# A change to a kernel

A Trainium2 kernel in raw Bass. Each change is traced through the code before it is run; then its result is given, and at the end why.

## The inputs

The reference program's inputs, by name, type and shape:

~~~text
x: float32 [3125, 256]
src: int32 [53125]
dst: int32 [53125]
L0_gnn_w: float32 [1]
L0_gnn_W1: float32 [64, 256]
L0_gnn_W2: float32 [32, 64]
L0_gnn_W3: float32 [256, 32]
L0_mix_Wq: float32 [256, 256]
L0_mix_Wkv: float32 [512, 256]
L0_mix_Wproj: float32 [256, 256]
L0_mix_bproj: float32 [256]
L0_ffn_router_w: float32 [8, 256]
L0_ffn_w1: float32 [8, 256, 256]
L0_ffn_b1: float32 [8, 256]
L0_ffn_w2: float32 [8, 256, 256]
L0_ffn_b2: float32 [8, 256]
~~~

## The kernel

This version passes the check below. Parts that the changes do not touch are left out, as marked.

~~~python
from contextlib import ExitStack
import concourse.bass as bass
import concourse.mybir as mybir
from concourse.alu_op_type import AluOpType as ALU
F32, F16, BF16 = mybir.dt.float32, mybir.dt.float16, mybir.dt.bfloat16
F32R = mybir.dt.float32r
I32, U32 = mybir.dt.int32, mybir.dt.uint32
ACT = mybir.ActivationFunctionType
AX_X = mybir.AxisListType.X
N, D = 3125, 256
NE = 53125
TP = 125
NT = N // TP
J = 5
G = NT // J
EC = NE // TP
P = 128
H1, H2 = 64, 32
NX = 8
HD = 32
NH = D // HD
EPS = 1e-5
MAGIC = 12582912.0
CB = 2 * TP
# ... lines 25 to 32 left out
NBLK = len(BLOCKS)
# ... lines 34 to 37 left out
CAP = N + P + 3
NULLS = MC - -(-N // P)
RR = NX * CAP + NULLS * P
NOWHERE = 4096.0
CTX0 = 128
assert NG == NB * TP and GT * W == TP and NE % TP == 0
def build(nc, a, out):
    ztab = nc.dram_tensor("ztab", (N, 3 * H1), BF16, kind="Internal").ap()
    codes = nc.dram_tensor("codes", (NE, 1), F32, kind="Internal").ap()
    xs = nc.dram_tensor("xs", (2 * RR, ROW), F32, kind="Internal").ap()
    with ExitStack() as ctx:
        def sb(name, shape, dt=F32):
            return ctx.enter_context(nc.sbuf_tensor(name, shape, dt))
        def sem(name):
            return ctx.enter_context(nc.semaphore(name))
        bank = [ctx.enter_context(nc.psum_tensor(f"bank{i}", [P, 512], F32)) for i in range(8)]
        agg = bank[0:3]
        lg_ps = bank[3]
        m0, m1, h0, h1 = bank[4:8]
# ... lines 57 to 62 stand in the diff
        class Region:
            def __init__(self, name, words):
                self.t, self.at, self.words = sb(name, [P, words]), 0, words
            def restart(self, at=0):
                self.at = at
                return self
            def take(self, rows, n, dt=F32):
                words = n if dt in (F32, I32) else (n + 1) // 2
                v = self.t[0:rows, self.at:self.at + words]
                self.at += words
                assert self.at <= self.words
                return v if dt == F32 else v.bitcast(dt)[:, 0:n]
        rows = sb("rows", [TP, NT, ROW])
        xb = rows[:, :, 0:D]
        r = Region("region_z", NT * H1 + NT * 3 * H1 // 2)
        z = r.take(TP, NT * H1).rearrange("p (t h) -> p t h", t=NT)
        zparts = r.take(TP, NT * 3 * H1, BF16).rearrange("p (t s h) -> p t s h", t=NT, s=3)
        r.restart()
        h2T = r.take(H2, N)
        r = Region("region_q", NT * 2 * TP)
        qp_all = r.take(P, NT * 2 * TP).rearrange("p (t n) -> p t n", t=NT)
        r = Region("region_a", GT * (KW + P) + 2 * NT * P + 2)
        koh = r.take(P, 2 * GT * KW, BF16).rearrange("p (s c n) -> p s c n", s=2, c=GT)
# ... lines 86 to 92 stand in the diff
        tkT = r.take(P, 4 * J * TP).rearrange("p (s k n) -> p s k n", s=2, k=2)
        xT = r.take(P, 2 * D).rearrange("p (s d) -> p s d", s=2)
        hT = r.take(P, 2 * D).rearrange("p (s d) -> p s d", s=2)
        ys = r.take(P, 4 * D).rearrange("p (s d) -> p s d", s=4)
        xch = r.take(P, XB * ROW).rearrange("p (s d) -> p s d", s=XB)
        to_row = r.take(P, NCH, I32)
        past = r.take(1, 2 * MC * NX).rearrange("p (r c x) -> p r c x", r=2, c=MC)
        upto = r.take(1, 2 * NX * NX).rearrange("p (r x y) -> p r x y", r=2, x=NX)
        r.restart()
        spill_rows = r.take(TP, 3 * H1, BF16).rearrange("p (s h) -> p s h", s=3)
        spill_l = r.take(TP, TP, BF16)
        spill_t = r.take(TP, NT + 1, BF16)[:, 0:NT]
        spill_dst = r.take(TP, 1, I32)
        spill_rhs = r.take(TP, N + 1, BF16)[:, 0:N]
        WROW = 4 * D + 2
        r = Region("region_w", NX * WROW)
        src = r.take(TP, EC, I32)
        gid = r.take(TP, EC)
        rnd = r.take(TP, EC)
        code = r.take(TP, EC)
        diag = r.take(TP, TP)
# ... lines 114 to 129 stand in the diff
        dst_rows = r.take(TP, NB * EC, I32).rearrange("p (b n) -> p b n", b=NB)
        value = r.take(TP, NB * P).rearrange("p (b n) -> p b n", b=NB)
        inside = r.take(TP, NB * P, F16).rearrange("p (b n) -> p b n", b=NB)
        keyf = r.take(P, NG)
        r.restart()
        b2rows = r.take(2 * 32 + 1, NX * D)
        b2part = r.take(2 * 32 + 1, NX * D, BF16)
        r.restart()
        wc = r.take(P, 3 * WROW).rearrange("p (s f) -> p s f", s=3)
        b2c = r.take(P, 3 * D, BF16).rearrange("p (s f) -> p s f", s=3)
        dst = sb("dst", [TP, EC], I32)
        tile_of = sb("tile_of", [TP, EC])
        local = sb("local", [TP, EC])
        wq = sb("wq", [P, 2, D])
        wkv = sb("wkv", [P, 2, 2 * D])
        wp = sb("wp", [P, 2, D])
        w1g = sb("w1g", [P, 2, H1])
        w2g = sb("w2g", [2 * H1, H2])
        w3g = sb("w3g", [H2, D])
# ... lines 149 to 165 left out
        before = sb("before", [TP, TP], BF16)
# ... lines 167 to 172 left out
        chunk_of = sb("chunk_of", [1, MC])
        chunk_row = sb("chunk_row", [1, 2, MC])
        stats = sb("stats", [TP, NT, 6])
        mv = sb("mv", [TP, NT, 2])
        std = sb("std", [TP, NT])
        rstd = sb("rstd", [TP, NT])
        shift = sb("shift", [TP, NT])
        ahead = sb("ahead", [TP, NB])
        row_f = sb("row_f", [TP, NB])
        row_i = sb("row_i", [TP, NB], I32)
        start_f = sb("start_f", [TP, NB])
        start_i = sb("start_i", [TP, NB], I32)
        held = sb("held", [TP, 1])
        unheld = sb("unheld", [P, 1])
        spill = sb("spill", [P, 1], I32)
        keys = sb("keys", [P, NG, 2], BF16)
        locs = sb("locs", [P, NG, 2], BF16)
        zr = sb("zr", [TP, J, H1])
        mout = sb("mout", [P, 2, D])
# ... lines 192 to 198 stand in the diff
        mv2 = sb("mv2", [TP, 2, J, 2])
        std2 = sb("std2", [TP, 2, J])
        rstd2 = sb("rstd2", [TP, 2, J])
        shift2 = sb("shift2", [TP, 2, J])
        lg = sb("lg", [TP, J, NX])
        top = sb("top", [TP, J, NX])
        top_at = sb("top_at", [TP, J, NX], U32)
        top_atf = sb("top_atf", [TP, J, 2])
        ex = sb("ex", [TP, J])
        exs = sb("exs", [TP, J])
        oh = sb("oh", [TP, J, 2, NX], BF16)
        ohs = sb("ohs", [TP, 2, NX])
        cum = sb("cum", [TP, 2 * NX], BF16)
        place = sb("place", [TP, J, 2 * NX])
        slot_f = sb("slot_f", [TP, J, 2])
        slot_i = sb("slot_i", [TP, NT, 2], I32)
        held_of = sb("held_of", [1, 2, NX])
        nch = sb("nch", [1, 2, NX])
        ends = sb("ends", [1, 2, NX])
# ... lines 218 to 225 left out
        x_in = [sem(f"x_in{g}") for g in range(G)]
        pool_set, pool_step, iotas_set, eps_set, dve_step, act_step = map(sem, (
            "pool_set", "pool_step", "iotas_set", "eps_set", "dve_step", "act_step"))
        stats_done, std_done, shift_done, xn_done, xn_added, bp_added = map(sem, (
            "stats_done", "std_done", "shift_done", "xn_done", "xn_added", "bp_added"))
        t1_ready, t1_copied, zq_ready, z_copied, q_read, kv_ready, k_read, v_read = map(sem, (
            "t1_ready", "t1_copied", "zq_ready", "z_copied", "q_read", "kv_ready", "k_read", "v_read"))
        k_done, qp_done, ctx_used, ctx_ready, ctx_masked, mout_ready, mout_done = map(sem, (
            "k_done", "qp_done", "ctx_used", "ctx_ready", "ctx_masked", "mout_ready", "mout_done"))
        zstep, zparts_done, ztab_stored = map(sem, ("zstep", "zparts_done", "ztab_stored"))
# ... lines 236 to 239 left out
        value_done, held_done, held_ready, turned, keys_done, spill_known = map(sem, (
            "value_done", "held_done", "held_ready", "turned", "keys_done", "spill_known"))
        pad_zeroed, wident_done, koh_done, loh_done, chunk_ready, adj_done = map(sem, (
            "pad_zeroed", "wident_done", "koh_done", "loh_done", "chunk_ready", "adj_done"))
        turned_in = [sem(f"turned_in{s}") for s in range(2)]
        summed, agg_ready = map(sem, ("summed", "agg_ready"))
        den_ready, den_inv, widened, den_spread, qn_done, mix_ready, mix_added = map(sem, (
            "den_ready", "den_inv", "widened", "den_spread", "qn_done", "mix_ready", "mix_added"))
# ... lines 248 to 250 left out
        w_in, b2_in, b2_step, b2_done, rows_set, null_set, nulls_stored = map(sem, (
            "w_in", "b2_in", "b2_step", "b2_done", "rows_set", "null_set", "nulls_stored"))
# ... lines 253 to 276 left out
        def store_pad(eng, r2, e):
            at = eng.value_load(pad_of[0:1, r2 * NX + e:r2 * NX + e + 1], min_val=0, max_val=2 * RR - P)
            eng.dma_start(xs[bass.ds(at, P), :], null[:]).then_inc(pads_stored[r2], 16)
        block = ctx.enter_context(nc.Block())
        @block.sync
        def _(sp):
            def load_x(g):
                tiles = a["x"].rearrange("(g t p) d -> g p t d", p=TP, g=G)[g]
                sp.dma_start(xb[0:112, g * J:(g + 1) * J, :], tiles[0:112]).then_inc(x_in[g], 16)
                sp.dma_start(xb[112:TP, g * J:(g + 1) * J, :], tiles[112:TP]).then_inc(x_in[g], 16)
            load_x(0)
            sp.dma_start(src, a["src"].rearrange("(p c) -> p c", p=TP)).then_inc(edges_in, 16)
            sp.dma_start(dst[:], a["dst"].rearrange("(p c) -> p c", p=TP)).then_inc(edges_in, 16)
            sp.dma_start(w1g[:], a["W1T"].rearrange("(k p) h -> p k h", p=P)).then_inc(z_in, 16)
            sp.dma_start(wq[:], a["WqT"].rearrange("(k p) h -> p k h", p=P)).then_inc(q_in, 16)
            sp.dma_start(wkv[:], a["WkvT"].rearrange("(k p) h -> p k h", p=P)).then_inc(kv_in, 16)
            for g in range(1, G):
                load_x(g)
            sp.dma_start(wself[:], a["w"].rearrange("(a b) -> a b", a=1).to_broadcast([TP, 1])).then_inc(gnn_in, 16)
            sp.dma_start(w2g[0:H1, :], a["W2T"]).then_inc(gnn_in, 16)
            sp.dma_start(w2g[H1:2 * H1, :], a["W2T"]).then_inc(gnn_in, 16)
            sp.dma_start(w3g[:], a["W3T"]).then_inc(gnn_in, 16)
            sp.dma_start(bp[:], a["bp"].rearrange("(a d) -> a d", a=1).to_broadcast([TP, D])).then_inc(mix_in, 16)
            sp.dma_start(wp[:], a["WpT"].rearrange("(k p) h -> p k h", p=P)).then_inc(mix_in, 16)
            sp.wait_ge(codes_done, 1)
            sp.dma_start(codes.rearrange("(p c) a -> p (c a)", p=TP), code).then_inc(codes_stored, 16)
            sp.dma_start(rw[:], a["rT"].rearrange("(k p) h -> p k h", p=P)).then_inc(ffn_in, 16)
            sp.wait_ge(null_set, 1)
            for r2 in range(2):
# ... lines 306 to 319 stand in the diff
                                 ).then_inc(w_in, 16)
            sp.dma_start(w_all[:, :, 4 * D:WROW], a["b1T"].rearrange("p (e k) -> p e k", e=NX)).then_inc(w_in, 16)
            sp.wait_ge(b2_step, 1)
# ... lines 323 to 333 stand in the diff
                             ).then_inc(x2_stored[g % 3], 16)
            def load_chunk(c):
                at = sp.value_load(row_of[0:1, c:c + 1], min_val=0, max_val=2 * RR - P)
                if c >= XB:
                    sp.wait_ge(ys_done, c - XB + 1)
                sp.dma_start(xch[:, c % XB, :], xs[bass.ds(at, P), :]).then_inc(xch_in[c % XB], 16)
            sp.wait_ge(rows_known, 1)
            for e in range(NX // 2):
                store_pad(sp, 0, e)
            sp.wait_ge(table_done, 1)
            sp.wait_ge(nulls_stored, 32)
            sp.wait_ge(pads_stored[0], NX * 16)
            sp.wait_ge(sent[0], NT * 16)
            for c in range(NCH):
                if c == MC:
                    sp.wait_ge(pads_stored[1], NX * 16)
                    sp.wait_ge(sent[1], NT * 16)
                load_chunk(c)
                if XB <= c < XB + NX:
# ... lines 353 to 356 left out
        def _(pool):
# ... lines 358 to 367 left out
            nc.gpsimd.memset(b2all[:], 0.0).then_inc(rows_set, 1)
            nc.gpsimd.memset(rows[:, :, D:ROW], 0.0).then_inc(rows_set, 1)
            pool.wait_ge(pool_step, 2)
            nc.gpsimd.affine_select(out=ident[:], in_=ident[:], compare_op=ALU.not_equal, fill=1.0, base=0,
                                    pattern=[[-1, P]], channel_multiplier=1).then_inc(pool_set, 1)
            nc.gpsimd.iota(group_of[:], [[TP, NB]], base=0, channel_multiplier=1,
                           allow_small_or_imprecise_dtypes=True)
            nc.gpsimd.iota(group_dst[:], [[TP * W, NB]], base=0, channel_multiplier=W,
                           allow_small_or_imprecise_dtypes=True)
            nc.gpsimd.iota(iota16[:], [[1, P]], base=0, channel_multiplier=0,
                           allow_small_or_imprecise_dtypes=True)
            nc.gpsimd.iota(iota_x[:], [[0, J], [1, NX]], base=0, channel_multiplier=0,
                           allow_small_or_imprecise_dtypes=True).then_inc(iotas_set, 1)
            blocks = same_head[:].rearrange("p (b c) -> p b c", c=HD)
            nc.gpsimd.affine_select(out=blocks, in_=blocks, compare_op=ALU.is_ge, fill=0.0, base=0,
                                    pattern=[[-HD, P // HD], [0, HD]], channel_multiplier=1).then_inc(pool_step, 1)
            pool.wait_ge(pool_step, 3)
            nc.gpsimd.affine_select(out=blocks, in_=blocks, compare_op=ALU.is_ge, fill=0.0, base=HD - 1,
# ... lines 386 to 394 stand in the diff
                                        pattern=[[1, TP]], channel_multiplier=-1)
                for s in range(2):
                    nc.gpsimd.affine_select(out=lane_in[:, s:s + 1], in_=lane_in[:, s:s + 1], compare_op=ALU.is_ge,
                                            fill=0.0, base=-32 * (s + 1), pattern=[[0, 1]], channel_multiplier=1)
                nc.gpsimd.iota(token_of[:], [[TP, NT]], base=0, channel_multiplier=1,
                               allow_small_or_imprecise_dtypes=True).then_inc(rows_set, 1)
                nc.gpsimd.iota(base[:], [[RR, 2], [CAP, NX]], base=0, channel_multiplier=0,
                               allow_small_or_imprecise_dtypes=True)
                nc.gpsimd.iota(e_diff[:], [[1, NX], [-1, NX]], base=0, channel_multiplier=0,
                               allow_small_or_imprecise_dtypes=True)
                nc.gpsimd.iota(chunk_of[:], [[1, MC]], base=0, channel_multiplier=0,
                               allow_small_or_imprecise_dtypes=True)
                nc.gpsimd.iota(chunk_row[:], [[RR, 2], [P, MC]], base=0, channel_multiplier=0,
                               allow_small_or_imprecise_dtypes=True).then_inc(rows_set, 1)
                pool.wait_ge(rows_set, 4)
                nc.gpsimd.tensor_copy(rows[:, :, D], token_of[:]).then_inc(rows_set, 1)
            def keep(t):
                pool.wait_ge(xn_done, t + 1)
                nc.gpsimd.tensor_tensor(xb[:, t, :], xb[:, t, :], xn[:, t % 2, :], ALU.add).then_inc(xn_added, 1)
            def split_z(g):
                here = slice(g * J, (g + 1) * J)
                pool.wait_ge(z_copied, (g + 1) * J)
                nc.gpsimd.tensor_copy(zparts[:, here, 0, :], z[:, here, :]).then_inc(zstep, 1)
                pool.wait_ge(zstep, g * 3 + 1)
                nc.gpsimd.tensor_tensor(zr[:], z[:, here, :], zparts[:, here, 0, :], ALU.subtract).then_inc(zstep, 1)
                pool.wait_ge(zstep, g * 3 + 2)
                nc.gpsimd.tensor_copy(zparts[:, here, 1, :], zr[:]).then_inc(zstep, 1)
                pool.wait_ge(zstep, g * 3 + 3)
                nc.gpsimd.tensor_tensor(zparts[:, here, 2, :], zr[:], zparts[:, here, 1, :],
                                        ALU.subtract).then_inc(zparts_done, 1)
            def add_bias(g):
                here = xb[:, g * J:(g + 1) * J, :]
                pool.wait_ge(mix_in, 32)
                pool.wait_ge(xn_added, (g + 1) * J)
                nc.gpsimd.tensor_tensor(here, here, bp[:].rearrange("p (a d) -> p a d", a=1).to_broadcast([TP, J, D]),
                                        ALU.add).then_inc(bp_added, 1)
            for t in range(NT):
                keep(t)
                if t == 3:
                    pool.wait_ge(row_done, 1)
                    for b in range(NB):
                        nc.gpsimd.indirect_dma_start(
                            dst_rows[:, b, :], None, a["dst"].rearrange("(p c) -> p c", p=TP),
                            bass.IndirectOffsetOnAxis(row_i[:, b:b + 1], 0)).then_inc(rows_in[b], 16)
                if t == 6:
                    pool.wait_ge(start_done, 1)
                    pool.wait_ge(codes_stored, 16)
                    for b in range(NB):
# ... lines 443 to 451 stand in the diff
            def split_b2(n):
                if n == 0:
                    pool.wait_ge(b2_in, 48)
                else:
                    pool.wait_ge(b2_step, n + 1)
                if n == 6:
                    nc.gpsimd.tensor_copy(b2all[0:65, :, :].rearrange("p e d -> p (e d)"), b2rows).then_inc(b2_done, 1)
                elif n % 3 == 0:
                    nc.gpsimd.tensor_copy(b2part, b2rows).then_inc(b2_step, 1)
                elif n % 3 == 1:
                    nc.gpsimd.tensor_scalar(b2part, b2part, lane_in[:, n // 3:n // 3 + 1], None, ALU.mult
# ... lines 463 to 475 stand in the diff
                    split_b2(t - 6)
            pool.wait_ge(ztab_stored, 16)
            pool.wait_ge(spill_known, 1)
            with pool.If(pool.value_load(spill[0:1, 0:1], min_val=0, max_val=1) > 0):
                pool.wait_ge(summed, NT)
                pool.sem_inc(spill_summed, 1)
                with pool.Fori(0, EC) as c:
                    pool.wait_ge(spill_summed, c + 1)
                    nc.gpsimd.tensor_copy(spill_dst, dst[:, bass.ds(c, 1)]).then_inc(spill_copied, 1)
                    pool.wait_ge(spill_copied, c + 1)
                    pool.sem_inc(passed, 1)
                    nc.gpsimd.indirect_dma_start(
                        spill_rows.rearrange("p s h -> p (s h)"), None, ztab,
                        bass.IndirectOffsetOnAxis(spill_dst, 0)).then_inc(spill_landed, 16)
                pool.wait_ge(spill_summed, EC + 1)
            for b in range(NB):
                pool.wait_ge(rows_in[b], 16)
                pool.wait_ge(wins_landed[b], 16)
# ... lines 494 to 501 left out
            for g in range(1, G):
                send(g, 0)
                send(g - 1, 1)
            send(G - 1, 1)
# ... lines 506 to 519 left out
        def _(act):
# ... lines 521 to 523 left out
            def copy_transposed(t):
# ... lines 525 to 527 left out
                nc.scalar.copy(xnT[:, t % 2, :, :], (m0, m1)[t % 2][:, 0:CB].rearrange("p (k n) -> p k n", k=2)
                               ).then_inc(t1_copied, 1)
            def z_q_and_k(t):
                s = t % 2
                act.wait_ge(zq_ready, t + 1)
                nc.scalar.copy(z[:, t, :], (h0, h1)[s][0:TP, 0:H1]).then_inc(z_copied, 1)
                if t >= 2:
                    act.wait_ge(qp_done, t - 1)
                nc.scalar.activation(eq[:, s, :], (h0, h1)[s][:, P:P + CB], ACT.Exp)
                nc.scalar.activation(rq[:, s, :], (h0, h1)[s][:, P:P + CB], ACT.Relu).then_inc(q_read, 1)
                act.wait_ge(kv_ready, t + 1)
                if t >= 2:
                    act.wait_ge(k_done, t - 1)
                nc.scalar.activation(ek[:, s, :], (y0, y1)[s][0:TP, 0:D], ACT.Exp)
                nc.scalar.activation(rk[:, s, :], (y0, y1)[s][0:TP, 0:D], ACT.Relu).then_inc(k_read, 1)
            copy_transposed(0)
            for t in range(NT):
                if t == 2:
                    act.wait_ge(stats_done, 2)
                    nc.scalar.activation(std[:, J:NT], mv[:, J:NT, 1], ACT.Sqrt, bias=epsc[:]).then_inc(std_done, 1)
                if t + 1 < NT:
                    copy_transposed(t + 1)
                z_q_and_k(t)
            def store_chunks(n):
                t, i = divmod(n, NBLK)
                lo, hi = BLOCKS[i]
# ... lines 554 to 561 stand in the diff
                               ).then_inc(adj_done, 1)
            for t in range(-1, NT):
                if t == 0:
                    act.wait_ge(mout_ready, 1)
                    nc.scalar.copy(mout[:].rearrange("p c d -> p (c d)"), mix_ps[:]).then_inc(mout_done, 1)
                for i in range(NBLK):
                    if t + 1 < NT:
                        store_chunks(NBLK * (t + 1) + i)
            act.wait_ge(agg_ready, 1)
            for j in range(3):
                nc.scalar.activation(h1T[:, j * 4 * TP:(j + 1) * 4 * TP], agg[j][:, 0:4 * TP], ACT.Relu
                                     ).then_inc(h1_done, 1)
            nc.scalar.activation(h1T[0:H1, 3 * 4 * TP:3 * 4 * TP + TP], lg_ps[0:H1, 0:TP], ACT.Relu
                                 ).then_inc(h1_done, 1)
            act.wait_ge(ztab_stored, 16)
            def store_h2(n):
                lo, hi = BLOCKS[n]
                act.wait_ge(g2_ready, n + 1)
                nc.scalar.activation(h2T[:, lo * TP:hi * TP], (m0, m1)[0][0:H2, 0:(hi - lo) * TP], ACT.Relu
# ... lines 581 to 591 left out
            def copy_tokens(g):
# ... lines 593 to 597 left out
                nc.scalar.copy(tkT[:, g % 2, :, 4 * TP:5 * TP], h0[:, 0:CB].rearrange("p (k n) -> p k n", k=2)
# ... lines 599 to 603 left out
            for g in range(G):
                if g + 1 < G:
# ... lines 606 to 608 left out
                if g + 1 < G:
                    copy_tokens(g + 1)
                if g + 2 < G:
# ... lines 612 to 635 left out
        def _(dve):
            step = [0]
            def link(ins):
                step[0] += 1
                ins.then_inc(dve_step, 1)
                dve.wait_ge(dve_step, step[0])
            def moments(t0, t1, first):
# ... lines 643 to 646 left out
                link(last)
# ... lines 648 to 650 left out
            def shifts(t0, t1, n):
                dve.wait_ge(std_done, n)
                link(nc.vector.reciprocal(rstd[:, t0:t1], std[:, t0:t1]))
# ... lines 654 to 656 left out
            def normalize(t):
                if t >= 2:
                    dve.wait_ge(t1_ready, t - 1)
                    dve.wait_ge(xn_added, t - 1)
                nc.vector.tensor_scalar(xn[:, t % 2, :], xb[:, t, :], rstd[:, t:t + 1], shift[:, t:t + 1],
                                        ALU.mult, ALU.add).then_inc(xn_done, 1)
            def values(t):
# ... lines 664 to 666 left out
                if t >= 2:
                    dve.wait_ge(ctx_used, t - 1)
                nc.vector.tensor_copy(vb[:, s, :], (y0, y1)[s][0:TP, D:2 * D]).then_inc(v_read, 1)
            def queries(t):
                s = t % 2
                dve.wait_ge(q_read, t + 1)
                nc.vector.scalar_tensor_tensor(qp_all[:, t, :], eq[:, s, :], 1.0, rq[:, s, :], ALU.min, ALU.add
                                               ).then_inc(qp_done, 1)
            def keys_of(t):
                s = t % 2
                dve.wait_ge(k_read, t + 1)
                nc.vector.scalar_tensor_tensor(kb[:, s, :], ek[:, s, :], 1.0, rk[:, s, :], ALU.min, ALU.add
                                               ).then_inc(k_done, 1)
            def make_codes():
                dve.wait_ge(edges_in, 32)
                nc.vector.tensor_scalar(rnd, dst[:], 1.0 / W, 0.5 / W - 0.5, ALU.mult, ALU.add)
                link(nc.vector.tensor_scalar(local[:], src, 1.0 / TP, 0.5 / TP - 0.5, ALU.mult, ALU.add))
                nc.vector.tensor_scalar(gid, rnd, MAGIC, -MAGIC, ALU.add, ALU.add)
                nc.vector.tensor_scalar(tile_of[:], local[:], MAGIC, -MAGIC, ALU.add, ALU.add)
                link(nc.vector.scalar_tensor_tensor(code, dst[:], float(P), src, ALU.mult, ALU.add))
                nc.vector.scalar_tensor_tensor(local[:], tile_of[:], -float(TP), src, ALU.mult, ALU.add)
                link(nc.vector.scalar_tensor_tensor(code, gid, float(CODE - P * W), code, ALU.mult, ALU.add))
# ... lines 689 to 692 left out
            def find_rows():
# ... lines 694 to 697 left out
                link(nc.vector.tensor_tensor(
                    cmpf, first, group_of[:].rearrange("p (b a) -> p b a", a=1).to_broadcast([TP, NB, TP]), ALU.is_lt))
                link(nc.vector.tensor_reduce(ahead[:], cmpf, AX_X, ALU.add))
                link(nc.vector.tensor_scalar(row_f[:], ahead[:], -1.0, 0.0, ALU.add, ALU.max))
                nc.vector.tensor_copy(row_i[:], row_f[:]).then_inc(row_done, 1)
            def find_starts():
# ... lines 704 to 707 left out
                link(last)
                link(nc.vector.tensor_reduce(ahead[:], below, AX_X, ALU.add))
                link(nc.vector.scalar_tensor_tensor(start_f[:], row_f[:], float(EC), ahead[:], ALU.mult, ALU.add))
                nc.vector.tensor_scalar(start_i[:], start_f[:], float(NE - P), None, ALU.min).then_inc(start_done, 1)
            def read_windows():
                for b in range(NB):
                    dve.wait_ge(wins_landed[b], 16)
                link(nc.vector.tensor_tensor(
# ... lines 716 to 718 left out
                link(nc.vector.tensor_scalar(inside, value, 0.0, None, ALU.is_ge))
                flat = "p b n -> p (b n)"
                link(nc.vector.scalar_tensor_tensor(inside.rearrange(flat), value.rearrange(flat), float(CODE),
                                                    inside.rearrange(flat), ALU.is_lt, ALU.mult))
                nc.vector.tensor_reduce(held[:], inside.rearrange(flat), AX_X, ALU.add).then_inc(held_done, 1)
            def make_keys():
                dve.wait_ge(held_ready, 1)
                link(nc.vector.tensor_scalar(unheld[:], spare[:, 504:505], NE - 0.5, None, ALU.is_lt))
                nc.vector.tensor_copy(spill[:], unheld[:]).then_inc(spill_known, 1)
                link(nc.vector.tensor_scalar(unheld[:], unheld[:], 1.0e6, None, ALU.mult))
                for k, (lo, hi) in enumerate(((0, 4 * TP), (4 * TP, NG))):
# ... lines 730 to 732 left out
                    link(nc.vector.tensor_scalar(keyf[:, lo:hi], got, 1.0 / P, 0.5 / P - 0.5, ALU.mult, ALU.add))
                    link(nc.vector.tensor_scalar(keyf[:, lo:hi], keyf[:, lo:hi], MAGIC, -MAGIC, ALU.add, ALU.add))
# ... lines 735 to 738 left out
                    nc.vector.tensor_scalar(keys[:, lo:hi, :], twice, unheld[:, 0:1], None, ALU.add
                                            ).then_inc(keys_done, 1)
# ... lines 741 to 755 left out
            link(moments(0, J, 0))
# ... lines 757 to 761 left out
            for t in range(NT):
# ... lines 763 to 771 left out
                if t == 1:
                    link(moments(3 * J, NT, 3 * J))
# ... lines 774 to 779 left out
                if t == 11:
                    make_keys()
                    dve.wait_ge(keys_done, 2)
                    dve.wait_ge(gnn_in, 64)
                    nc.vector.tensor_scalar(wident[:], ident[0:TP, 0:TP], wself[:, 0:1], None, ALU.mult
                                            ).then_inc(wident_done, 1)
                if t == 13:
                    key_onehots(0)
                if t == 15:
                    local_onehots(0)
                if t == 17:
                    key_onehots(1)
                if t == 19:
                    local_onehots(1)
            dve.wait_ge(ctx_ready, 1)
            for c in range(2):
                nc.vector.tensor_tensor(mctx[:, c, :], lg_ps[:, CTX0 + c * P:CTX0 + (c + 1) * P], same_head[:], ALU.mult)
            nc.vector.memset(ksum_of[:], 0.0)
            link(nc.vector.tensor_copy(ksum[:], lg_ps[:, CTX0 + 2 * P:CTX0 + 2 * P + 2]))
            for c in range(2):
                heads = slice(c * NH // 2, (c + 1) * NH // 2)
                last = nc.vector.tensor_scalar(ksum_of[:, c, heads],
                                               same_head[:].rearrange("p (h a) -> p h a", a=HD)[:, :, 0],
# ... lines 803 to 812 stand in the diff
                    dve.wait_ge(mix_ready, t - 1)
                nc.vector.tensor_tensor(qn[:, t % 2, :], spread_ps[:, 0:CB], qp_all[:, t, :],
                                        ALU.mult).then_inc(qn_done, 1)
            def mix_add(t):
# ... lines 817 to 829 stand in the diff
                dve.wait_ge(summed, NT)
                with dve.Fori(0, EC) as c:
                    dve.wait_ge(spill_landed, c * 16 + 16)
                    dve.sem_inc(passed, 1)
                    nc.vector.tensor_scalar(spill_l, iota16[0:TP, 0:TP], local[:, bass.ds(c, 1)], None, ALU.is_equal)
                    nc.vector.tensor_scalar(spill_t, iota16[0:TP, 0:NT], tile_of[:, bass.ds(c, 1)], None,
                                            ALU.is_equal).then_inc(spill_step, 1)
                    dve.wait_ge(spill_step, c + 1)
                    nc.vector.tensor_tensor(
                        spill_rhs.rearrange("p (t l) -> p t l", t=NT),
                        spill_l.rearrange("p (a l) -> p a l", a=1).to_broadcast([TP, NT, TP]),
                        spill_t.rearrange("p (t a) -> p t a", a=1).to_broadcast([TP, NT, TP]), ALU.mult
                    ).then_inc(spill_ready, 1)
                dve.wait_ge(spill_summed, EC)
            mix_add(NT - 1)
            dve.wait_ge(ztab_stored, 16)
            for n in range(1, NBLK, 2):
                lo, hi = BLOCKS[n]
                dve.wait_ge(g2_ready, n + 1)
                nc.vector.tensor_scalar(h2T[:, lo * TP:hi * TP], (m0, m1)[1][0:H2, 0:(hi - lo) * TP], 0.0, None,
                                        ALU.max).then_inc(h2_dve, 1)
            def chain(ins):
                link(ins)
# ... lines 853 to 869 left out
            def scale(g):
# ... lines 871 to 873 left out
                chain(nc.vector.reciprocal(rstd2[:, g % 2, :], std2[:, g % 2, :]))
# ... lines 875 to 894 left out
            def weigh(g):
                tiles = slice(g * J, (g + 1) * J)
                dve.wait_ge(ex_done, g + 1)
                chain(nc.vector.tensor_scalar(exs[:], ex[:], 1.0, None, ALU.add))
                chain(nc.vector.reciprocal(rows[:, tiles, D + 1], exs[:]))
# ... lines 900 to 908 left out
                if g + 1 < G:
# ... lines 910 to 918 left out
            for g in range(G):
                if g + 1 < G:
                    scale(g + 1)
                choose(g)
                if g + 2 < G:
# ... lines 924 to 984 left out
        def _(pe):
# ... lines 986 to 991 left out
            def transpose(t):
# ... lines 993 to 995 left out
                for k in range(2):
                    last = nc.tensor.transpose((m0, m1)[t % 2][:, k * TP:(k + 1) * TP],
                                               xn[:, t % 2, k * P:(k + 1) * P], ident[0:TP, 0:TP])
                last.then_inc(t1_ready, 1)
            def project(t):
# ... lines 1001 to 1007 left out
                for k in range(2):
                    last = nc.tensor.matmul((h0, h1)[s][0:TP, 0:H1], xnT[:, s, k, :], w1g[:, k, :],
# ... lines 1010 to 1012 left out
                for c in range(2):
                    for k in range(2):
                        last = nc.tensor.matmul((h0, h1)[s][:, P + c * TP:P + (c + 1) * TP], wq[:, k, c * P:(c + 1) * P],
                                                xnT[:, s, k, :], start=(k == 0), stop=(k == 1))
# ... lines 1017 to 1022 left out
                for k in range(2):
                    last = nc.tensor.matmul((y0, y1)[s][0:TP, 0:2 * D], xnT[:, s, k, :], wkv[:, k, :],
                                            start=(k == 0), stop=(k == 1))
                last.then_inc(kv_ready, 1)
            def context(t):
# ... lines 1028 to 1030 left out
                for c in range(2):
                    f = slice(c * P, (c + 1) * P)
                    nc.tensor.matmul(lg_ps[:, CTX0 + c * P:CTX0 + (c + 1) * P], vb[:, s, f], kb[:, s, f], start=False,
                                     stop=False, skip_group_check=True)
                    last = nc.tensor.matmul(lg_ps[:, CTX0 + 2 * P + c:CTX0 + 2 * P + c + 1], kb[:, s, f], ones[:, 0:1],
                                            start=False, stop=False, skip_group_check=True)
                last.then_inc(ctx_used, 1)
            zero(lg_ps[:, 0:CTX0 + nctx], True)
            transpose(0)
            for t in range(NT):
# ... lines 1041 to 1058 left out
                if t == 12:
                    pe.wait_ge(keys_done, 1)
# ... lines 1061 to 1068 left out
                    pe.wait_ge(loh_done, t + 1)
                if n >= 2:
                    pe.wait_ge(adj_done, n - 1)
                for c in range(lo, hi):
                    last = nc.tensor.matmul(chunk_ps[n % 2][:, (c - lo) * TP:(c - lo + 1) * TP], loh[:, t % 2, c, :],
                                            koh[:, t % 2, c, 0:TP], start=True, stop=True)
                last.then_inc(chunk_ready, 1)
            def add_up(t, i):
                if i == 0:
                    pe.wait_ge(turned_in[t % 2], (t // 2 + 1) * 16)
                last = None
                for part in range(3):
                    for b in ((i, i + 3) if i < 3 else (NBLK - 1,)):
                        lo, hi = BLOCKS[b]
                        last = nc.tensor.matmul(block_out(b), zparts[:, t, part, :], adjT[0:TP, t % 2, lo:hi, 0:TP],
                                                start=False, stop=False, skip_group_check=True)
                if i == 3:
                    first, end = rows_of(t)
                    to = agg[(t % HALF_TILES) // 4][first:end, (t % 4) * TP:(t % 4 + 1) * TP] if t < NT - 1 else \
# ... lines 1088 to 1100 stand in the diff
                    pe.wait_ge(qn_done, t)
# ... lines 1102 to 1113 stand in the diff
                                            start=(c == 0), stop=(c == 1))
                last.then_inc(mix_ready, 1)
            pe.wait_ge(pool_set, 2)
            pe.wait_ge(k_read, NT)
            pe.wait_ge(v_read, NT)
            pe.wait_ge(keys_done, 2)
            for ps in agg:
                zero(ps[:], True)
            pe.wait_ge(z_copied, NT)
            pe.wait_ge(q_read, NT)
            pe.wait_ge(zparts_done, G)
            pe.wait_ge(wident_done, 1)
            for t in range(-1, NT + 1):
                if t == 0:
                    pe.wait_ge(mix_in, 32)
                    pe.wait_ge(ctx_masked, 1)
                    for c in range(2):
# ... lines 1131 to 1142 stand in the diff
                        attend(t - 1)
            with pe.If(pe.value_load(spill[0:1, 0:1], min_val=0, max_val=1) > 0):
                with pe.Fori(0, EC) as c:
                    pe.wait_ge(spill_ready, c + 1)
                    for part in range(3):
                        for b, (lo, hi) in enumerate(BLOCKS):
                            last = nc.tensor.matmul(block_out(b), spill_rows[:, part, :], spill_rhs[:, lo * TP:hi * TP],
                                                    start=False, stop=False, skip_group_check=True)
                    last.then_inc(spill_summed, 1)
            for ps in agg:
                zero(ps[:, 0:4 * TP], False)
            zero(lg_ps[:, 0:TP], False).then_inc(agg_ready, 1)
            pe.wait_ge(mix_added, NT)
            pe.wait_ge(h1_done, 4)
            def graph2(n):
                lo, hi = BLOCKS[n]
                half = (n // 3) * H1 if n < NBLK - 1 else 0
                at = (n % 3) * 4 * TP if n < NBLK - 1 else 3 * 4 * TP
                if n >= 2:
# ... lines 1162 to 1165 left out
                nc.tensor.matmul((m0, m1)[n % 2][0:H2, 0:(hi - lo) * TP], w2g[half:half + H1, :],
                                 h1T[half:half + H1, at:at + (hi - lo) * TP], start=True, stop=True
# ... lines 1168 to 1179 left out
            def transpose_tokens(g):
# ... lines 1181 to 1183 left out
                for j in range(J):
                    for k in range(2):
                        ps = (m0, m1)[k][:, j * TP:(j + 1) * TP] if j < 4 else h0[:, k * TP:(k + 1) * TP]
# ... lines 1187 to 1218 left out
            for g in range(G):
                if g + 2 < G:
                    graph3(g + 2)
                if g + 1 < G:
# ... lines 1223 to 1225 left out
            pe.wait_ge(lg_read, G)
# ... lines 1227 to 1259 left out
            pe.wait_ge(pos_read, G)
            pe.wait_ge(x2_done, G * J)
            pe.wait_ge(tkT_done, G * 3)
# ... lines 1263 to 1292 left out
~~~

## The check

Each version is built for the chip and then run in the instruction-level simulator with its race detector on. The run must end, and the outputs must be finite and agree with the reference within bounds. A version can fail by a data race, a semaphore race, a deadlock, NaN or inf, wrong values, a read of memory that it has not written, or a refusal by the build. The simulator fills memory that was never written with NaN and refuses most reads of bytes that still belong to an earlier tile.

## Change 1, to the kernel above

~~~diff
--- before.py
+++ after.py
@@ -57,6 +57,7 @@
         y0, y1, spare = bank[0:3]
         chunk_ps = (m0, m1)
         spread_ps, mix_ps = h0, h1
+        den_ps = h0[0:TP, CB:CB + NH]
         by_token = [y0[0:TP, 0:D], y0[0:TP, D:2 * D], y1[0:TP, 0:D], y1[0:TP, D:2 * D], spare[0:TP, 0:D]]
         pos_ps = h1
         xt_ps, hid_ps, y_ps = (y0, y1), (m0, m1), (h0, h1)
@@ -86,7 +87,20 @@
         loh = r.take(P, 2 * GT * P, BF16).rearrange("p (s c n) -> p s c n", s=2, c=GT)
         adj = r.take(P, 2 * NT * P, BF16).rearrange("p (s t n) -> p s t n", s=2, t=NT)
         r.take(P, 2)
+        adjT_at = r.at
         adjT = r.take(P, 2 * NT * P, BF16).rearrange("p (s t n) -> p s t n", s=2, t=NT)
+        r.restart(adjT_at)
+        xn = r.take(TP, 2 * D).rearrange("p (s d) -> p s d", s=2)
+        xnT = r.take(P, 4 * TP).rearrange("p (s k n) -> p s k n", s=2, k=2)
+        ek = r.take(TP, 2 * D).rearrange("p (s d) -> p s d", s=2)
+        rk = r.take(TP, 2 * D).rearrange("p (s d) -> p s d", s=2)
+        kb = r.take(TP, 2 * D).rearrange("p (s d) -> p s d", s=2)
+        vb = r.take(TP, 2 * D).rearrange("p (s d) -> p s d", s=2)
+        assert r.at <= adjT_at + NT * P
+        r.restart(adjT_at - 2 - NT * P // 2)
+        eq = r.take(P, 4 * TP).rearrange("p (s n) -> p s n", s=2)
+        rq = r.take(P, 4 * TP).rearrange("p (s n) -> p s n", s=2)
+        assert r.at <= adjT_at - 2
         r.restart()
         h1T = r.take(P, (HALF_TILES + 1) * TP)
         x2 = r.take(TP, 3 * J * D).rearrange("p (s j d) -> p s j d", s=3, j=J)
@@ -114,16 +128,6 @@
         cmpf = r.take(TP, NB * TP, F16).rearrange("p (b n) -> p b n", b=NB)
         win = r.take(TP, NB * P).rearrange("p (b n) -> p b n", b=NB)
         below = r.take(TP, NB * (EC + 1), F16).rearrange("p (b n) -> p b n", b=NB)[:, :, 0:EC]
-        assert r.at <= 4 * D * NX // 2
-        r.restart(4 * D * NX // 2)
-        xn = r.take(TP, 2 * D).rearrange("p (s d) -> p s d", s=2)
-        xnT = r.take(P, 4 * TP).rearrange("p (s k n) -> p s k n", s=2, k=2)
-        eq = r.take(P, 4 * TP).rearrange("p (s n) -> p s n", s=2)
-        rq = r.take(P, 4 * TP).rearrange("p (s n) -> p s n", s=2)
-        ek = r.take(TP, 2 * D).rearrange("p (s d) -> p s d", s=2)
-        rk = r.take(TP, 2 * D).rearrange("p (s d) -> p s d", s=2)
-        kb = r.take(TP, 2 * D).rearrange("p (s d) -> p s d", s=2)
-        vb = r.take(TP, 2 * D).rearrange("p (s d) -> p s d", s=2)
         r.restart()
         w_all = r.take(P, NX * WROW).rearrange("p (e f) -> p e f", e=NX)
         r = Region("region_c", 3 * WROW + 3 * D // 2 + 260)
@@ -192,7 +196,7 @@
         mctx = sb("mctx", [P, 2, P])
         ksum = sb("ksum", [P, 2])
         ksum_of = sb("ksum_of", [P, 2, NH])
-        den = sb("den", [TP, 2, NT * NH])
+        den = sb("den", [TP, 2, 2 * NH])
         wide = sb("wide", [TP, 2, D])
         qn = sb("qn", [P, 2, 2 * TP])
         stats2 = sb("stats2", [TP, 2, J, 6])
@@ -306,14 +310,8 @@
                 sp.dma_start(xs[r2 * RR + NX * CAP:(r2 + 1) * RR, :].rearrange("(b p) d -> p b d", p=P),
                              null[:].rearrange("p (a d) -> p a d", a=1).to_broadcast([P, NULLS, ROW])
                              ).then_inc(nulls_stored, 16)
-            sp.wait_ge(zparts_done, G)
-            sp.dma_start(ztab.rearrange("(t p) h -> p t h", p=TP),
-                         zparts.rearrange("p t s h -> p t (s h)")).then_inc(ztab_stored, 16)
             sp.wait_ge(keys_done, 2)
             sp.wait_ge(codes_stored, 16)
-            sp.wait_ge(ctx_used, NT)
-            sp.wait_ge(xn_added, NT)
-            sp.wait_ge(qp_done, NT)
             for k in range(2):
                 for at, name in ((k * D, "w1"), ((2 + k) * D, "w2")):
                     sp.dma_start(w_all[:, :, at:at + D], a[name].rearrange("e (k p) f -> k p e f", p=P)[k]
@@ -323,11 +321,17 @@
             for s in range(3):
                 sp.dma_start(b2rows[32 * s:32 * s + 1, :], a["b2"].rearrange("(a e) d -> a (e d)", a=1)
                              ).then_inc(b2_in, 16)
+            sp.wait_ge(xn_added, NT)
+            sp.wait_ge(ctx_used, NT)
             for t in range(NT):
                 sp.wait_ge(adj_done, NBLK * (t + 1))
                 if t >= 2:
                     sp.wait_ge(summed, t - 1)
                 sp.dma_start_transpose(adjT[:, t % 2, :, :], adj[:, t % 2, :, :]).then_inc(turned_in[t % 2], 16)
+                if t == 12:
+                    sp.wait_ge(zparts_done, G)
+                    sp.dma_start(ztab.rearrange("(t p) h -> p t h", p=TP),
+                                 zparts.rearrange("p t s h -> p t (s h)")).then_inc(ztab_stored, 16)
             for g in range(G):
                 sp.wait_ge(x2_done, (g + 1) * J)
                 sp.dma_start(out.rearrange("(g j p) d -> g p j d", p=TP, j=J)[g], x2[:, g % 3, :, :]
@@ -386,9 +390,7 @@
                                     pattern=[[HD, P // HD], [0, HD]], channel_multiplier=-1)
             pool.wait_ge(pool_set, 1)
             nc.gpsimd.tensor_copy(ident16[:], ident[:]).then_inc(pool_set, 1)
-            for s in range(2):
-                last = nc.gpsimd.memset(adj[:, s, :, TP:P], 0.0)
-            last.then_inc(pad_zeroed, 1)
+            nc.gpsimd.memset(adj[:, 0, :, TP:P], 0.0).then_inc(pad_zeroed, 1)
             def set_tables():
                 pool.wait_ge(rows_set, 3)
                 nc.gpsimd.affine_select(out=before[:], in_=before[:], compare_op=ALU.is_gt, fill=0.0, base=0,
@@ -443,9 +445,14 @@
                         nc.gpsimd.indirect_dma_start(
                             win[:, b, :], None, codes,
                             bass.IndirectOffsetOnAxis(start_i[:, b:b + 1], 0)).then_inc(wins_landed[b], 16)
+                if t == 16:
+                    pool.wait_ge(keys_done, 2)
+                    nc.gpsimd.memset(b2rows, 0.0).then_inc(b2_step, 1)
                 if t % J == J - 1 and t // J >= 1:
                     split_z(t // J - 1)
                     add_bias(t // J - 1)
+            pool.wait_ge(qp_done, NT)
+            nc.gpsimd.memset(adj[:, 1, :, TP:P], 0.0).then_inc(pad_zeroed, 1)
             split_z(G - 1)
             add_bias(G - 1)
             set_tables()
@@ -463,13 +470,11 @@
                                             ).then_inc(b2_step, 1)
                 else:
                     nc.gpsimd.tensor_tensor(b2rows, b2rows, b2part, ALU.subtract).then_inc(b2_step, 1)
-            pool.wait_ge(keys_done, 2)
-            nc.gpsimd.memset(b2rows, 0.0).then_inc(b2_step, 1)
-            pool.wait_ge(den_inv, 1)
             for t in range(NT):
+                pool.wait_ge(den_inv, t + 1)
                 if t >= 2:
                     pool.wait_ge(den_spread, t - 1)
-                heads = den[:, 1, t * NH:(t + 1) * NH].rearrange("p (h a) -> p h a", a=1)
+                heads = den[:, 1, t % 2 * NH:(t % 2 + 1) * NH].rearrange("p (h a) -> p h a", a=1)
                 nc.gpsimd.tensor_copy(wide[:, t % 2, :].rearrange("p (h a) -> p h a", a=HD),
                                       heads.to_broadcast([TP, NH, HD])).then_inc(widened, 1)
                 if 6 <= t < 13:
@@ -554,8 +559,8 @@
                 act.wait_ge(chunk_ready, n + 1)
                 if t >= 2 and i == 0:
                     act.wait_ge(turned_in[t % 2], t // 2 * 16)
-                if n == 0:
-                    act.wait_ge(pad_zeroed, 1)
+                if t < 2 and i == 0:
+                    act.wait_ge(pad_zeroed, t + 1)
                 w = hi - lo
                 to = adj[:, t % 2, :, 0:TP].rearrange("p t (c u) -> p c t u", u=W)[:, lo:hi, :, :]
                 nc.scalar.copy(to, chunk_ps[n % 2][:, 0:w * TP].rearrange("p (c t u) -> p c t u", c=w, t=NT)
@@ -803,10 +808,16 @@
                                                ksum[:, c:c + 1], None, ALU.mult)
             last.then_inc(ctx_masked, 1)
             dve.wait_ge(bp_added, G)
-            def invert():
-                dve.wait_ge(den_ready, 1)
-                link(nc.vector.tensor_scalar(den[:, 0, :], mix_ps[0:TP, 0:NT * NH], 1e-6, None, ALU.max))
-                nc.vector.reciprocal(den[:, 1, :], den[:, 0, :]).then_inc(den_inv, 1)
+            def invert(t):
+                if t == 0:
+                    dve.wait_ge(den_ready, 1)
+                else:
+                    dve.wait_ge(den_spread, t)
+                if t >= 2:
+                    dve.wait_ge(widened, t - 1)
+                heads = slice(t % 2 * NH, (t % 2 + 1) * NH)
+                link(nc.vector.tensor_scalar(den[:, 0, heads], den_ps, 1e-6, None, ALU.max))
+                nc.vector.reciprocal(den[:, 1, heads], den[:, 0, heads]).then_inc(den_inv, 1)
             def divide(t):
                 dve.wait_ge(den_spread, t + 1)
                 if t >= 2:
@@ -817,13 +828,15 @@
                 dve.wait_ge(mix_ready, t + 1)
                 nc.vector.tensor_tensor(xb[:, t, :], xb[:, t, :], mix_ps[0:TP, 0:D], ALU.add
                                         ).then_inc(mix_added, 1)
-            invert()
+            invert(0)
             for t in range(NT):
                 if t + 2 < NT:
                     key_onehots(t + 2)
                 if t + 2 < NT:
                     local_onehots(t + 2)
                 divide(t)
+                if t + 1 < NT:
+                    invert(t + 1)
                 if t >= 1:
                     mix_add(t - 1)
             with dve.If(dve.value_load(spill[0:1, 0:1], min_val=0, max_val=1) > 0):
@@ -1088,13 +1101,11 @@
                         lg_ps[0:H1, 0:TP]
                     last = nc.tensor.matmul(to, z[:, t, :], wident[:], start=False, stop=False, skip_group_check=True)
                     last.then_inc(summed, 1)
-            def denominators():
-                pe.wait_ge(mout_done, 1)
-                for t in range(NT):
-                    for c in range(2):
-                        last = nc.tensor.matmul(mix_ps[0:TP, t * NH:(t + 1) * NH], qp_all[:, t, c * TP:(c + 1) * TP],
-                                                ksum_of[:, c, :], start=(c == 0), stop=(c == 1))
-                last.then_inc(den_ready, 1)
+            def denominators(t):
+                for c in range(2):
+                    last = nc.tensor.matmul(den_ps[:, 0:NH], qp_all[:, t, c * TP:(c + 1) * TP], ksum_of[:, c, :],
+                                            start=(c == 0), stop=(c == 1))
+                return last
             def spread(t):
                 pe.wait_ge(widened, t + 1)
                 if t >= 1:
@@ -1102,12 +1113,12 @@
                 for c in range(2):
                     last = nc.tensor.transpose(spread_ps[:, c * TP:(c + 1) * TP], wide[:, t % 2, c * P:(c + 1) * P],
                                                ident[0:TP, 0:TP])
+                if t + 1 < NT:
+                    last = denominators(t + 1)
                 last.then_inc(den_spread, 1)
             def attend(t):
                 pe.wait_ge(qn_done, t + 1)
-                if t == 0:
-                    pe.wait_ge(den_inv, 1)
-                else:
+                if t >= 1:
                     pe.wait_ge(mix_added, t)
                 for c in range(2):
                     last = nc.tensor.matmul(mix_ps[0:TP, 0:D], qn[:, t % 2, c * TP:(c + 1) * TP], mout[:, c, :],
@@ -1131,12 +1142,15 @@
                         last = nc.tensor.matmul(mix_ps[:, c * D:(c + 1) * D], mctx[:, c, :], wp[:, c, :],
                                                 start=True, stop=True)
                     last.then_inc(mout_ready, 1)
-                    denominators()
+                    pe.wait_ge(mout_done, 1)
                 for i in range(NBLK):
                     if t + 1 < NT:
                         count_chunks(NBLK * (t + 1) + i)
                     if t >= 1 and i < 4:
                         add_up(t - 1, i)
+                    if t == -1 and i == 4:
+                        pe.wait_ge(ctx_masked, 1)
+                        denominators(0).then_inc(den_ready, 1)
                     if 0 <= t < NT and i == 4:
                         spread(t)
                     if t >= 1 and i == 6:
~~~

### Trace

1. Hunks in order.
   - h1: `den_ps = h0[0:TP, CB:CB + NH]`, bank h0 columns 250:258.
   - h2: xn, xnT, ek, rk, kb, vb move over adjT; eq, rq move over adj slot 1 (region_a).
   - h3: the same names leave region_w.
   - h4: den shrinks to two slots of 8.
   - h5: SP loses the zparts_done wait and ztab store there, and the ctx_used, xn_added and qp_done waits before the w loads.
   - h6: SP gains xn_added and ctx_used waits before the transposes, and the ztab store after t == 12.
   - h7: the early pad memset covers slot 0 only.
   - h8: Pool clears b2rows at t == 16 and adj slot 1's pad after qp_done.
   - h9: Pool waits den_inv per tile.
   - h10: ACT waits pad_zeroed t + 1 for t < 2.
   - h11, h12: DVE inverts per tile.
   - h13 to h15: PE computes denominators per tile, and mout_done is waited at t == 0.

2. Space in region_a. From adjT_at: xn 512, xnT 500, then ek, rk, kb, vb at 512 each, 3060 words; the bound is NT*P = 25*128 = 3200. eq and rq start at adjT_at - 2 - 1600. adj is 3200 words followed by the 2-word gap, so this is the first word of slot 1; 500 + 500 = 1000 of 1600. Both asserts hold, slot 0 is untouched, and adjT keeps its address.

3. Can a transpose overwrite live data in adjT? Its writer is `sp.dma_start_transpose(adjT[:, t % 2, :, :], ...)`, now behind `xn_added, NT` and `ctx_used, NT`. Pool's reads of xn end with xn_added 25. PE's reads of xn and xnT feed the projections, and kb and vb are read by context, whose last matmul gives ctx_used. The Trainium skill states that matmuls start and complete in program order, so ctx_used 25 covers earlier PE reads. ek and rk are read by `keys_of`, whose kb the context matmuls consume. All six tenants are dead.

4. Can adj slot 1 be written while eq or rq is live? DVE's `queries` is their last reader and increments qp_done. Pool waits `qp_done, NT` before `memset(adj[:, 1, :, TP:P])`, the second pad_zeroed. ACT's first slot 1 store is t = 1, i = 0, waiting `pad_zeroed, 2`. Slot 0 at t = 0 waits 1, matching the early memset. From t = 2 the pads persist because stores write 0:TP only. The pads are written before SP reads slot 1, since adj_done for t = 1 follows pad_zeroed 2. This is ordered.

5. Does Pool's qp_done wait make a cycle? It follows every keep(t), so normalize is fully served; DVE's last queries needs ACT's q_read and PE's projections, none needing later Pool work. DVE asks bp_added G only after the loop. PE's zparts_done G wait also comes after its projections. No cycle appears.

6. The w loads now start after `keys_done, 2` and `codes_stored, 16`. Printed tenants of region_w are src, gid, rnd, code, diag, cmpf, win, below. code is covered by codes_stored; win and below feed value and start_i, which precede make_keys; xn and its companions have left. The uses of diag are left out, but no removed wait is shown to guard it. In the printed lines nothing there is read after keys_done.

7. b2rows at t == 16: region_c holds dst_rows, value, inside, keyf, all inputs to keys_done 2, the wait retained before the memset. Can Pool block DVE there? DVE calls make_keys at its t = 11 and Pool at 16 needs xn_done 17. The windows were fetched at Pool t = 6, so make_keys needs nothing beyond Pool's trip 16. SP waits b2_step 1 before its three row loads; split_b2(0) waits b2_in 48. The step numbering is unchanged.

8. The ztab store. At t == 12 SP waits zparts_done 5, already demanded by PE before its main loop. Pool, ACT and DVE wait ztab_stored only after their tile loops or the gather, and transposes 13 to 24 follow without needing them. zparts is not reused before h2T, whose two writers wait ztab_stored 16. This closes.

9. First denominators. At t = -1, i = 4 PE waits ctx_masked and writes h0. Earlier ACT reads of h0 are ended by z_copied 25 and q_read 25. ctx_masked comes after DVE's qp_all and ksum_of writes. chunk_ps is m0/m1 and ACT's mout copy reads h1, so h0 has no other user. The operands are [128,125] against [128,8], output 125 by 8 fp32 in one bank.

10. Does the new group share h0 safely with the transposes? Spread(t) writes 0:250, then denominators(t + 1) writes 250:258 with start on c = 0. The Trainium skill says a first matmul clears the bank's written bits, not its data; the transposes are finished and nothing accumulates onto them, so both results stand. den_spread rides the last matmul, covering both.

11. Bank conflict on h0 between DVE and PE. Divide(0) and invert(1) both read after den_spread 1. PE's next h0 write is spread(1), waiting widened 2, which follows den_inv 2 from invert(1), and qn_done 1 from divide(0). Trip 12: spread(12) needs widened 13, hence invert(12), and qn_done 12. Last: spread(24) issues no denominators and DVE issues no invert(25). den_ready is met only by denominators(0), and spread(0) needs invert(0). Closed on every trip.

12. den slots. Invert(2) rewrites slot 0 after `widened, 1`, meaning Pool copied tile 0; that copy waited den_inv 1, so the old reciprocal finished too. The linked max precedes each reciprocal. wide still waits den_spread t - 1.

13. Progress. DVE trip t needs den_spread t + 1, from PE spread(t); that needs widened t + 1, from invert(t) in DVE trip t - 1. Attend(t - 1) needs mix_added t - 1, from mix_add(t - 2), also trip t - 1. key_onehots(t + 2) reuses a slot counted in PE trip t - 1. Each dependence points backwards. For attend(0), removal of den_inv asks who protects h1: `pe.wait_ge(mout_done, 1)` at t == 0 orders ACT's copy first, and no denominators live there now.

14. No fault survives. The riskiest access is DVE's read of den_ps beside PE's writes in bank h0, closed by `pe.wait_ge(widened, t + 1)` through den_inv; next is adj slot 1, closed by qp_done and pad_zeroed 2. The remaining risk lies in omitted readers such as those of diag. The forecast is a pass.

Verdict before the run: it passes the check (chance of passing: 86 in 100).

### Result

The version passed the check.

## Why change 1 passed

A near version failed with a data race:

~~~text
PsumBankConflict: PSUM bank conflict (core 0): DVE READ(bank6) and the earlier PE WRITE(bank6) both use PSUM bank 6, partitions 0-31, and nothing orders them: the earlier instruction is PE instruction #415 and engine DVE is only synchronized with PE instructions through #413.
Prior Instruction I-7099 :  PE Matmult out=[dt.float32@bank6_set+250:[[512, 125], [1, 8]]] in=[dt.float32@ksum_of_set+8:[[16, 128], [1, 8]], dt.float32@region_q_set+375:[[6250, 128], [1, 125]]] start_tensor_calc=False stop_tensor_calc=True tile_size=(128, 128) tile_position=(0, 0)  update:S[den_ready]++1
[cut]
~~~

From that version to this one:

~~~diff
--- before.py
+++ after.py
@@ -329,5 +329,5 @@
                     sp.wait_ge(summed, t - 1)
                 sp.dma_start_transpose(adjT[:, t % 2, :, :], adj[:, t % 2, :, :]).then_inc(turned_in[t % 2], 16)
-                if t == 1:
+                if t == 12:
                     sp.wait_ge(zparts_done, G)
                     sp.dma_start(ztab.rearrange("(t p) h -> p t h", p=TP),
@@ -810,5 +810,8 @@
             dve.wait_ge(bp_added, G)
             def invert(t):
-                dve.wait_ge(den_ready, t + 1)
+                if t == 0:
+                    dve.wait_ge(den_ready, 1)
+                else:
+                    dve.wait_ge(den_spread, t)
                 if t >= 2:
                     dve.wait_ge(widened, t - 1)
@@ -1103,5 +1106,5 @@
                     last = nc.tensor.matmul(den_ps[:, 0:NH], qp_all[:, t, c * TP:(c + 1) * TP], ksum_of[:, c, :],
                                             start=(c == 0), stop=(c == 1))
-                last.then_inc(den_ready, 1)
+                return last
             def spread(t):
                 pe.wait_ge(widened, t + 1)
@@ -1111,7 +1114,7 @@
                     last = nc.tensor.transpose(spread_ps[:, c * TP:(c + 1) * TP], wide[:, t % 2, c * P:(c + 1) * P],
                                                ident[0:TP, 0:TP])
+                if t + 1 < NT:
+                    last = denominators(t + 1)
                 last.then_inc(den_spread, 1)
-                if t + 1 < NT:
-                    denominators(t + 1)
             def attend(t):
                 pe.wait_ge(qn_done, t + 1)
@@ -1148,5 +1151,5 @@
                     if t == -1 and i == 4:
                         pe.wait_ge(ctx_masked, 1)
-                        denominators(0)
+                        denominators(0).then_inc(den_ready, 1)
                     if 0 <= t < NT and i == 4:
                         spread(t)
~~~

The easiest place to break was bank 6 (h0), which now holds both `spread_ps`, columns 0:250, and `den_ps`, columns 250:258. DVE reads them with `divide(t)` and `invert(t + 1)` while PE has more writes for that bank.

In the passing version `last = denominators(t + 1)` comes before `last.then_inc(den_spread, 1)`, so the value that releases both DVE reads covers the transposes and the denominator matmuls. PE's next write to the bank, `spread(t + 1)`, waits `widened` t + 2, hence `invert(t + 1)`, and `qn_done` t + 1, hence `divide(t)`.

The near version put the increment on the last transpose and issued `denominators(t + 1)` afterwards. The blamed matmul reads `ksum_of_set+8` and `region_q_set+375`: c = 1, and 375 = 250 + 125, so t = 1. It is the second matmul of `denominators(1)`, #415. DVE was synchronized only through #413, which fits the last transpose of `spread(0)`. The DVE read is not named; it is likely that of `divide(0)`.

The deciding rule is the message's: same bank and partitions, nothing ordering them, disjoint columns being no excuse. The Trainium skill's PSUM page agrees that such an overlap raises `PSUM_COLLISION` on trn2.

The trace in hindsight. The forecast was right. Steps 10 and 11 decided it: "den_spread rides the last matmul, covering both", then the return path through `widened` and `qn_done`. Step 6 left the uses of `diag` open because those lines are omitted, and step 7's claim that `make_keys` needs nothing past Pool's trip 16 also leans on omitted lines; the run ended with no race or deadlock reported, which settles both for the simulator. A chip run of either version is not run.

To carry over. When a second matmul group moves into a PSUM bank and 32-partition quadrant that another engine reads, check that the increment releasing the reader sits on the last PE write there or on a later PE matmul or transpose, or comes with or after an explicit drain or a wait that covers that write, and that PE's next write there waits for every such read, whatever columns are used.
